# A change to a kernel

A Trainium2 kernel in raw Bass. Each change is traced through the code before it is run; then its result is given, and at the end why.

## The inputs

The reference program's inputs, by name, type and shape:

~~~text
x: float32 [8, 512, 512]
ctx_1024: float32 [8, 512, 512]
mask_BxS2_ik1: int32 [8, 512]
g_xattn: float32 [1]
g_ffn: float32 [1]
L0_xattn_Wq: float32 [512, 512]
L0_xattn_Wk: float32 [512, 512]
L0_xattn_Wv: float32 [512, 512]
L0_ffn_weight: float32 [512, 512]
L0_ffn_gate_w: float32 [8, 512]
L0_ffn_lora_U: float32 [8, 16, 512]
L0_ffn_lora_V: float32 [8, 512, 16]
~~~

## The kernel

This version passes the check below. Lines that stand in the diff are not repeated here, as marked.

~~~python
from contextlib import ExitStack
import concourse.bass as bass
from concourse import mybir
F32 = mybir.dt.float32
F32R = mybir.dt.float32r
I32 = mybir.dt.int32
ALU = mybir.AluOpType
ACT = mybir.ActivationFunctionType
AX = mybir.AxisListType
P = 128
MASK_FILL = -99999.0
LN_EPS = 1e-5
DMA = 16
def flamingo_block(nc, x, ctx_t, mask, g_xattn, g_ffn, wq, wk, wv_t, ffn_t, lora_v, out):
    B, S, D = x.shape
    E, G = 8, 16
    ER = E * G
    C = D // P
    NT = S // P
    N_FFN = D + ER + E
    HALF = D // 2
    TILES = B * NT
    assert S == D == 512 and ER == P and ffn_t.shape[1] == N_FFN and lora_v.shape[0] == ER
    with ExitStack() as stack:
        def sb(name, shape, dt=F32):
            return stack.enter_context(nc.sbuf_tensor(name, shape, dt))
        def psum(name, shape):
            return stack.enter_context(nc.psum_tensor(name, shape, F32))
        def sem(name):
            return stack.enter_context(nc.semaphore(name))
        a_hl = sb("a_hl", [P, 2, C, D], F32R)
        wv_hl = sb("wv_hl", [P, 2, C, D], F32R)
        ffn_hl = sb("ffn_hl", [P, 2, C, N_FFN], F32R)
        lora_v_hl = sb("lora_v_hl", [P, 2, D], F32R)
        xn_t_hl = sb("xn_t_hl", [P, 2, C, S], F32R)
        q_t_hl = sb("q_t_hl", [P, 2, C, S], F32R)
        ctx_t_hl = sb("ctx_t_hl", [P, 2, C, S], F32R)
        v_hl = sb("v_hl", [P, 2, NT, D], F32R)
        p_t_hl = sb("p_t_hl", [P, 2, NT, P], F32R)
        x2_t_hl = sb("x2_t_hl", [P, 2, C, P], F32R)
        tg_t_hl = sb("tg_t_hl", [P, 2, P], F32R)
        wq_hl, wk_hl = v_hl, q_t_hl
        x_in = sb("x_in", [P, NT, D])
        x_res = sb("x_res", [P, NT, D])
        xn = sb("xn", [P, NT, D])
        ctx_raw = sb("ctx_raw", [P, C, S])
        mask_raw = sb("mask_raw", [P, S], I32)
        keep = sb("keep", [P, S])
        fill = sb("fill", [P, S])
        prob = sb("prob", [P, 2, S])
        x2 = sb("x2", [P, NT, D])
        x2n = sb("x2n", [P, 2, D])
        out_sb = sb("out_sb", [P, 2, D])
        stage = sb("stage", [P, C * D])
        stage_ffn = sb("stage_ffn", [P, C * (N_FFN - D) + D])
        wq_raw, wk_raw = x2, x_res
        ident = sb("ident", [P, P])
        minus_half = sb("minus_half", [P, 1])
        gains = sb("gains", [P, 2])
        tanh_g = sb("tanh_g", [P, 2])
        ln1_stats = sb("ln1_stats", [P, NT, 6])
        ln1_mv = sb("ln1_mv", [P, NT, 2])
        ln1_ve = sb("ln1_ve", [P, NT])
        ln1_rstd = sb("ln1_rstd", [P, NT])
        ln2_stats = sb("ln2_stats", [P, 6])
        ln2_mv = sb("ln2_mv", [P, 2, 2])
        ln2_ve = sb("ln2_ve", [P, 2])
        ln2_rstd = sb("ln2_rstd", [P, 2])
        neg_max = sb("neg_max", [P, 2])
        p_sum = sb("p_sum", [P, 2])
        p_inv = sb("p_inv", [P, 2])
        p_scale = sb("p_scale", [P, 2])
        gate_neg_max = sb("gate_neg_max", [P, 2])
        gate_exp = sb("gate_exp", [P, 2, E])
        gate_sum = sb("gate_sum", [P, 2])
        gate_inv = sb("gate_inv", [P, 2])
        tg = sb("tg", [P, 2, P])
        ps_score = psum("ps_score", [P, S])
# ... lines 79 to 91 stand in the diff
        q_mm, q_hi, q_lo = sem("q_mm"), sem("q_hi"), sem("q_lo")
        xn_t_mm, xn_t_hi, xn_t_lo = sem("xn_t_mm"), sem("xn_t_hi"), sem("xn_t_lo")
        ln1_stat, ln1_aggr, xn_ready = sem("ln1_stat"), sem("ln1_aggr"), sem("xn_ready")
        x_kept = sem("x_kept")
        ln1_var, ln1_pow = sem("ln1_var"), sem("ln1_pow")
        ctx_hi, ctx_lo, mask_ready = sem("ctx_hi"), sem("ctx_lo"), sem("mask_ready")
        score_mm, score_masked, score_max, exp_done = sem("score_mm"), sem("score_masked"), sem("score_max"), sem("exp_done")
        p_t_mm, p_t_hi, p_t_lo = sem("p_t_mm"), sem("p_t_hi"), sem("p_t_lo")
        p_inverted, p_scaled = sem("p_inverted"), sem("p_scaled")
        ctx_mm, x2_ready = sem("ctx_mm"), sem("x2_ready")
        ln2_stat, ln2_aggr, ln2_var, ln2_pow, x2n_ready = (
            sem("ln2_stat"), sem("ln2_aggr"), sem("ln2_var"), sem("ln2_pow"), sem("x2n_ready"))
        x2_t_mm, x2_t_hi, x2_t_lo = sem("x2_t_mm"), sem("x2_t_hi"), sem("x2_t_lo")
        ffn_mm, gate_max, gate_exped, gate_inverted, tg_ready = (
            sem("ffn_mm"), sem("gate_max"), sem("gate_exped"), sem("gate_inverted"), sem("tg_ready"))
        tg_t_mm, tg_t_hi, tg_t_lo = sem("tg_t_mm"), sem("tg_t_hi"), sem("tg_t_lo")
        lora_mm, out_ready = sem("lora_mm"), sem("out_ready")
        def tile(b, i, back=0):
            b, i = b + (i - back) // NT, (i - back) % NT
            if isinstance(b, int) and not 0 <= b < B:
                return None
# ... lines 113 to 120 stand in the diff
            engine.wait_ge(semaphore, value)
            engine.sem_inc(waits_passed, 1)
        block = stack.enter_context(nc.Block())
        @block.sync
        def _(sp):
            def load_x(b, j):
                sp.dma_start(x_in[:, j, :], x[b, j * P:(j + 1) * P, :]).then_inc(x_loaded[j], DMA)
            def load_ctx(b):
                sp.dma_start(ctx_raw[:, :, :], ctx_t[b].rearrange("(c p) k -> p c k", p=P)).then_inc(ctx_loaded, DMA)
            def load_mask(b):
                sp.dma_start(mask_raw[:, :], mask.rearrange("(b o) s -> b o s", o=1)[b].broadcast_to([P, S])).then_inc(mask_loaded, DMA)
            def step(b, i):
                last = tile(b, i, 3)
                if last is not None:
                    sp.wait_ge(out_ready, count(*last))
                    lb, li = last
                    sp.dma_start(out[lb, li * P:(li + 1) * P, :], out_sb[:, li % 2, :]).then_inc(stored[li % 2], DMA)
                if i == 0 and tile(b, 0, -NT) is not None:
                    sp.wait_ge(ctx_lo, b + 1)
                    load_ctx(b + 1)
                    sp.wait_ge(mask_ready, 2 * (b + 1))
                    load_mask(b + 1)
                    for j in range(NT):
# ... lines 144 to 154 stand in the diff
            sp.dma_start(gains[:, 1:2], g_ffn.rearrange("(a n) -> a n", a=1).broadcast_to([P, 1])).then_inc(gain_in, DMA)
# ... lines 156 to 162 stand in the diff
                step(0, i)
            with sp.Fori(1, B - 1) as b:
                for i in range(NT):
                    step(b, i)
            for i in range(NT + 3):
                step(B - 1, i)
            for s in range(2):
                sp.wait_ge(stored[s], DMA * TILES // 2)
        @block.gpsimd
        def _(pool):
            def keep_x(b, j):
                if isinstance(b, int) and b == 0:
                    pool.wait_ge(x_loaded[j], DMA)
                else:
                    pool.wait_ge(x_loaded[j], (b + 1) * DMA)
                    wait_apart(pool, x2_ready, count(b - 1, j))
                nc.gpsimd.tensor_copy(x_res[:, j, :], x_in[:, j, :]).then_inc(x_kept, 1)
            def ln1_power(b):
                pool.wait_ge(ln1_var, b + 1)
                nc.gpsimd.tensor_tensor(ln1_rstd[:, :], ln1_ve[:, :], minus_half[:, :].broadcast_to([P, NT]), ALU.pow).then_inc(ln1_pow, 1)
            def step(b, i):
                t1 = tile(b, i, 1)
                if t1 is not None:
                    k = t1[1] % 2
                    pool.wait_ge(ln2_var, count(*t1))
                    nc.gpsimd.tensor_tensor(ln2_rstd[:, k:k + 1], ln2_ve[:, k:k + 1], minus_half[:, :], ALU.pow).then_inc(ln2_pow, 1)
                kept = tile(b, i, -(NT - 1))
                if kept is not None and not (isinstance(b, int) and b == 0 and i == 0):
                    keep_x(*kept)
                if i == 1 and tile(b, 0, -NT) is not None:
                    ln1_power(b + 1)
            nc.gpsimd.memset(ident[:, :], 0.0).then_inc(ident_zeroed, 1)
            nc.gpsimd.memset(minus_half[:, :], -0.5).then_inc(consts_ready, 1)
            pool.wait_ge(ident_zeroed, 1)
            nc.gpsimd.affine_select(out=ident[:, :], in_=ident[:, :], compare_op=ALU.not_equal, fill=1.0,
# ... lines 198 to 204 stand in the diff
                step(0, i)
            with pool.Fori(1, B - 1) as b:
                for i in range(NT):
                    step(b, i)
            for i in range(NT + 3):
                step(B - 1, i)
        @block.tensor
        def _(pe):
            def product(bank, lhs, rhs, cols, lhs_cols, k_chunks=C):
                for c in range(k_chunks):
                    for l, r in ((0, 0), (0, 1), (1, 0)):
                        mm = pe.matmul(bank, lhs[:, l, c, lhs_cols], rhs[:, r, c, cols],
                                       start=(c == 0 and l == r), stop=(c == k_chunks - 1 and l == 1))
                return mm
            def transposes(bank, tiles):
                for c, ap in enumerate(tiles):
                    mm = pe.transpose(bank[:, c * P:(c + 1) * P], ap, ident[:, :])
# ... lines 222 to 239 stand in the diff
                        pe.wait_ge(ctx_lo, b + 1)
                    if t1 is not None:
                        pe.wait_ge(score_masked, count(*t1))
# ... lines 243 to 256 stand in the diff
                        pe.wait_ge(v_lo, count(t1[0], NT - 1))
# ... lines 258 to 263 stand in the diff
                    for l, r in ((0, 0), (0, 1), (1, 0)):
                        for h in range(2):
                            mm = pe.matmul(bank[:, h, 0:HALF], tg_t_hl[:, l, :], lora_v_hl[:, r, h * HALF:(h + 1) * HALF],
                                           start=False, stop=(l == 1), skip_group_check=True)
                    mm.then_inc(lora_mm, 1)
# ... lines 269 to 335 stand in the diff
                step(0, i)
            with pe.Fori(1, B - 1) as b:
                for i in range(NT):
                    step(b, i)
            for i in range(NT + 3):
                step(B - 1, i)
        @block.scalar
        def _(act):
            def hi(ready, value, dst, src, done):
                act.wait_ge(ready, value)
# ... lines 346 to 399 stand in the diff
                for i in range(NT):
                    step(b, i)
            for i in range(NT + 3):
                step(B - 1, i)
        @block.vector
        def _(dve):
            def lo(ready, value, dst, src, high, done):
                dve.wait_ge(ready, value)
                nc.vector.tensor_tensor(dst, src, f32(high), ALU.subtract).then_inc(done, 1)
            def make_mask(b):
                dve.wait_ge(mask_loaded, (b + 1) * DMA)
                nc.vector.tensor_scalar(keep[:, :], mask_raw[:, :], 0, None, ALU.not_equal).then_inc(mask_ready, 1)
                nc.vector.tensor_scalar(fill[:, :], mask_raw[:, :], 0, MASK_FILL, ALU.is_equal, ALU.mult).then_inc(mask_ready, 1)
            def ln1_statistics(b, j):
                dve.wait_ge(x_loaded[j], (b + 1) * DMA)
                nc.vector.bn_stats(ln1_stats[:, j, :], x_in[:, j, :]).then_inc(ln1_stat, 1)
                wait_apart(dve, ln1_stat, count(b, j))
                nc.vector.bn_aggr(ln1_mv[:, j, :], ln1_stats[:, j, :]).then_inc(ln1_aggr, 1)
# ... lines 418 to 437 stand in the diff
                    dve.wait_ge(score_mm, count(*t0))
                    if i == 0:
                        dve.wait_ge(mask_ready, 2 * (b + 1))
                    nc.vector.tensor_tensor(prob[:, k, :], ps_score[:, :], keep[:, :], ALU.mult).then_inc(score_masked, 1)
                    wait_apart(dve, score_masked, count(*t0))
# ... lines 443 to 452 stand in the diff
                    dve.wait_ge(exp_done, count(*t1))
                    nc.vector.reciprocal(p_inv[:, k:k + 1], p_sum[:, k:k + 1]).then_inc(p_inverted, 1)
                    if isinstance(b1, int) and t1 == (0, 0):
                        dve.wait_ge(tanh_ready, 1)
                    dve.wait_ge(p_inverted, count(*t1))
                    nc.vector.tensor_scalar(p_scale[:, k:k + 1], p_inv[:, k:k + 1], tanh_g[:, 0:1], None, ALU.mult).then_inc(p_scaled, 1)
                    dve.wait_ge(x_kept, count(*t1))
                    dve.wait_ge(p_scaled, count(*t1))
                    dve.wait_ge(ctx_mm, count(*t1))
                    nc.vector.scalar_tensor_tensor(x2[:, i1, :], ps_ctx[:, :], p_scale[:, k:k + 1], x_res[:, i1, :],
                                                   ALU.mult, ALU.add).then_inc(x2_ready, 1)
                    dve.wait_ge(x2_ready, count(*t1))
                    nc.vector.bn_stats(ln2_stats[:, :], x2[:, i1, :]).then_inc(ln2_stat, 1)
                    wait_apart(dve, ln2_stat, count(*t1))
                    nc.vector.bn_aggr(ln2_mv[:, k, :], ln2_stats[:, :]).then_inc(ln2_aggr, 1)
                    dve.wait_ge(ln2_aggr, count(*t1))
                    nc.vector.tensor_scalar(ln2_ve[:, k:k + 1], ln2_mv[:, k, 1:2], LN_EPS, None, ALU.add).then_inc(ln2_var, 1)
                if t3 is not None:
                    b3, i3 = t3
                    dve.wait_ge(lora_mm, count(*t3))
                    before = tile(b, i, 5)
                    if before is not None:
                        dve.wait_ge(stored[i3 % 2], DMA * (before[0] * (NT // 2) + (before[1] // 2 + 1)))
                    nc.vector.scalar_tensor_tensor(out_sb[:, i3 % 2, :].rearrange("p (h n) -> p h n", h=2),
                                                   ps_ffn[i3 % 2][:, :, 0:HALF], tanh_g[:, 1:2],
                                                   x2[:, i3, :].rearrange("p (h n) -> p h n", h=2),
                                                   ALU.mult, ALU.add).then_inc(out_ready, 1)
                if t1 is not None:
                    k = t1[1] % 2
# ... lines 482 to 487 stand in the diff
                    dve.wait_ge(ffn_mm, count(*t2))
                    nc.vector.tensor_reduce(gate_neg_max[:, k:k + 1], ps_ffn[k][:, 1, n0:n0 + E], AX.X, ALU.max, negate=True).then_inc(gate_max, 1)
                    dve.wait_ge(gate_exped, count(*t2))
                    nc.vector.reciprocal(gate_inv[:, k:k + 1], gate_sum[:, k:k + 1]).then_inc(gate_inverted, 1)
                    dve.wait_ge(gate_inverted, count(*t2))
                    nc.vector.scalar_tensor_tensor(tg[:, k, :].rearrange("p (e r) -> p e r", e=E),
                                                   ps_ffn[k][:, 1, HALF:HALF + ER].rearrange("p (e r) -> p e r", e=E),
# ... lines 495 to 541 stand in the diff
                for i in range(NT):
                    step(b, i)
            for i in range(NT + 3):
                step(B - 1, i)
def kernel(x, ctx_1024, mask_BxS2_ik1, g_xattn, g_ffn, L0_xattn_Wq, L0_xattn_Wk, L0_xattn_Wv,
           L0_ffn_weight, L0_ffn_gate_w, L0_ffn_lora_U, L0_ffn_lora_V):
    import numpy as np
    import concourse.bacc as bacc
    from concourse.bass_utils import run_bass_kernel_spmd
    arr = lambda a: np.ascontiguousarray(np.asarray(a))
    E, R, D = L0_ffn_lora_U.shape
    arrays = {
        "x": arr(x),
        "ctx_t": arr(np.asarray(ctx_1024).transpose(0, 2, 1)),
        "mask": arr(mask_BxS2_ik1),
        "g_xattn": arr(g_xattn),
        "g_ffn": arr(g_ffn),
        "wq": arr(L0_xattn_Wq),
        "wk": arr(L0_xattn_Wk),
        "wv_t": arr(np.asarray(L0_xattn_Wv).T),
        "ffn_t": arr(np.concatenate([np.asarray(L0_ffn_weight), np.asarray(L0_ffn_lora_U).reshape(E * R, D),
                                     np.asarray(L0_ffn_gate_w)]).T),
        "lora_v": arr(np.asarray(L0_ffn_lora_V).transpose(0, 2, 1).reshape(E * R, -1)),
    }
    nc = bacc.Bacc("TRN2", target_bir_lowering=False, num_devices=1)
    args = [nc.dram_tensor(f"in_{n}", a.shape, mybir.dt.from_np(a.dtype), kind="ExternalInput").ap() for n, a in arrays.items()]
    out = nc.dram_tensor("out", arrays["x"].shape, F32, kind="ExternalOutput").ap()
    flamingo_block(nc, *args, out)
    r = run_bass_kernel_spmd(nc, [{f"in_{n}": a for n, a in arrays.items()}], core_ids=[0])
    return r.results[0]["out"]
~~~

## The check

Each version is built for the chip and then run in the instruction-level simulator with its race detector on. The run must end, and the outputs must be finite and agree with the reference within bounds. A version can fail by a data race, a semaphore race, a deadlock, NaN or inf, wrong values, a read of memory that it has not written, or a refusal by the build. The simulator fills memory that was never written with NaN and refuses most reads of bytes that still belong to an earlier tile.

## Change 1, to the kernel above

~~~diff
--- before.py
+++ after.py
@@ -79,13 +79,15 @@
         ps_ctx = psum("ps_ctx", [P, D])
         ps_work = [psum("ps_work0", [P, 512]), psum("ps_work1", [P, 512])]
         ps_ffn = [psum("ps_ffn0", [P, 2, 512]), psum("ps_ffn1", [P, 2, 512])]
-        wq_in, wk_in, wv_in, ffn_in, lora_in, gain_in = map(sem, ("wq_in", "wk_in", "wv_in", "ffn_in", "lora_in", "gain_in"))
+        wqk_in = [sem(f"wqk_in{c}") for c in range(C)]
+        wv_in, ffn_in, lora_in, gain_in = map(sem, ("wv_in", "ffn_in", "lora_in", "gain_in"))
         x_loaded = [sem(f"x_loaded{j}") for j in range(NT)]
         ctx_loaded, mask_loaded = sem("ctx_loaded"), sem("mask_loaded")
         stored = [sem("stored0"), sem("stored1")]
         waits_passed = sem("waits_passed")
         ident_zeroed, consts_ready = sem("ident_zeroed"), sem("consts_ready")
         tanh_ready = sem("tanh_ready")
+        wqk_hi, wqk_lo = sem("wqk_hi"), sem("wqk_lo")
         weight_hi, weight_lo = sem("weight_hi"), sem("weight_lo")
         a_mm, a_hi, a_lo = sem("a_mm"), sem("a_hi"), sem("a_lo")
         v_mm, v_hi, v_lo = sem("v_mm"), sem("v_hi"), sem("v_lo")
@@ -113,8 +115,24 @@
             return b, i
         def count(b, i):
             return b * NT + (i + 1)
-        def halves(ap):
-            return ap[:, 0], ap[:, 1]
+        WORK = (0, 1, 1, 0)
+        XN_WORK = (0, 0, 1, 1)
+        def p_t_bank(step):
+            return ps_work[WORK[step % NT]]
+        def x2_t_bank(step):
+            return ps_work[1 - WORK[step % NT]]
+        def v_bank(k):
+            return ps_work[(k + 1) % 2]
+        def q_bank(c):
+            return ps_work[c % 2]
+        def xn_t_bank(b, j):
+            if isinstance(b, int) and b == 0:
+                return (ps_score[:, :], ps_ctx[:, :], ps_ffn[0][:, 0, :], ps_ffn[0][:, 1, :])[j]
+            return ps_work[XN_WORK[j]][:, :]
+        def a_bank(m):
+            return ps_ffn[m // 2][:, m % 2, :]
+        def values_of(b):
+            return (2, 3) if isinstance(b, int) and b == 0 else (0, 1, 2, 3)
         def f32(ap):
             return ap.bitcast(F32)
         def wait_apart(engine, semaphore, value):
@@ -144,11 +162,12 @@
                         sp.wait_ge(x_kept, count(b, j))
                         sp.wait_ge(xn_ready, count(b, j))
                         load_x(b + 1, j)
-            sp.dma_start(wk_raw[:, :, :], wk.rearrange("(c p) n -> p c n", p=P)).then_inc(wk_in, DMA)
-            sp.dma_start(wq_raw[:, :, :], wq.rearrange("(c p) n -> p c n", p=P)).then_inc(wq_in, DMA)
+            for c in range(C):
+                for raw, w in ((wk_raw, wk), (wq_raw, wq)):
+                    sp.dma_start(raw[:, c, :], w[c * P:(c + 1) * P, :]).then_inc(wqk_in[c], DMA)
+            load_ctx(0)
             for j in range(NT):
                 load_x(0, j)
-            load_ctx(0)
             load_mask(0)
             sp.dma_start(stage[:, :].rearrange("p (c n) -> p c n", c=C), wv_t.rearrange("(c p) n -> p c n", p=P)).then_inc(wv_in, DMA)
             sp.dma_start(gains[:, 0:1], g_xattn.rearrange("(a n) -> a n", a=1).broadcast_to([P, 1])).then_inc(gain_in, DMA)
@@ -156,7 +175,7 @@
             sp.dma_start(stage_ffn[:, 0:C * (N_FFN - D)].rearrange("p (c n) -> p c n", c=C),
                          ffn_t[:, D:].rearrange("(c p) n -> p c n", p=P)).then_inc(lora_in, DMA)
             sp.dma_start(stage_ffn[:, C * (N_FFN - D):], lora_v).then_inc(lora_in, DMA)
-            sp.wait_ge(weight_lo, 3)
+            sp.wait_ge(weight_lo, 1)
             sp.dma_start(stage[:, :].rearrange("p (c n) -> p c n", c=C),
                          ffn_t[:, 0:D].rearrange("(c p) n -> p c n", p=P)).then_inc(ffn_in, DMA)
             for i in range(NT):
@@ -198,7 +217,7 @@
                                     base=0, pattern=[[-1, P]], channel_multiplier=1).then_inc(consts_ready, 1)
             pool.wait_ge(consts_ready, 2)
             ln1_power(0)
-            pool.wait_ge(weight_lo, 1)
+            pool.wait_ge(wqk_lo, 2 * C)
             for j in range(NT):
                 keep_x(0, j)
             for i in range(NT):
@@ -222,18 +241,24 @@
                 return mm
             def step(b, i):
                 t0, t1, t2, t3 = (tile(b, i, d) for d in range(4))
+                more = tile(b, 0, -NT) is not None
+                if i == 0:
+                    before = (q_lo, count(b, 2)), (q_lo, count(b, 3))
+                elif i == 1:
+                    before = (v_lo, count(b, 2)), (v_lo, count(b, 3))
+                elif more:
+                    before = (((tg_t_lo, tile(b, i, 4)), (xn_t_lo, (b + 1, 0))) if i == 2 else
+                              ((xn_t_lo, (b + 1, 1)), (xn_t_lo, (b + 1, 2))))
+                    before = [(s, count(*t)) for s, t in before if t is not None]
+                    before = (before[0], before[-1])
+                else:
+                    before = (tg_t_lo, count(*tile(b, i, 4))), (x2_t_lo, count(*tile(b, i, 3)))
+                    if i == 5:
+                        before = before[::-1]
                 if t1 is not None:
-                    before = tile(b, i, 4)
-                    if i == 0:
-                        pe.wait_ge(q_lo, count(b, NT - 1))
-                    elif i == 1:
-                        pe.wait_ge(v_lo, count(b, NT - 1))
-                    elif i == 3 and tile(b, 0, -NT) is not None:
-                        pe.wait_ge(xn_t_lo, count(b + 1, NT - 1))
-                    elif before is not None:
-                        pe.wait_ge(tg_t_lo, count(*before))
+                    pe.wait_ge(*before[0])
                     pe.wait_ge(exp_done, count(*t1))
-                    transposes(ps_work[0], [prob[:, t1[1] % 2, k * P:(k + 1) * P] for k in range(NT)]).then_inc(p_t_mm, 1)
+                    transposes(p_t_bank(i), [prob[:, t1[1] % 2, k * P:(k + 1) * P] for k in range(NT)]).then_inc(p_t_mm, 1)
                 if t0 is not None:
                     if i == 0:
                         pe.wait_ge(q_lo, count(b, NT - 1))
@@ -243,14 +268,15 @@
                     product(ps_score[:, :], q_t_hl, ctx_t_hl, slice(0, S), slice(i * P, (i + 1) * P)).then_inc(score_mm, 1)
                 if t2 is not None:
                     k = t2[1] % 2
+                    pe.wait_ge(*before[1])
                     pe.wait_ge(x2n_ready, count(*t2))
-                    transposes(ps_work[1], [x2n[:, k, c * P:(c + 1) * P] for c in range(C)]).then_inc(x2_t_mm, 1)
+                    transposes(x2_t_bank(i), [x2n[:, k, c * P:(c + 1) * P] for c in range(C)]).then_inc(x2_t_mm, 1)
                 if t3 is not None:
                     k = t3[1] % 2
                     if t1 is not None:
                         pe.wait_ge(p_t_lo, count(*t1))
                     pe.wait_ge(tg_ready, count(*t3))
-                    transposes(ps_work[0], [tg[:, k, :]]).then_inc(tg_t_mm, 1)
+                    transposes(p_t_bank(i), [tg[:, k, :]]).then_inc(tg_t_mm, 1)
                 if t1 is not None:
                     pe.wait_ge(p_t_lo, count(*t1))
                     if t1[1] == 0:
@@ -258,6 +284,10 @@
                     if t2 is not None:
                         pe.wait_ge(x2_ready, count(*t2))
                     product(ps_ctx[:, :], p_t_hl, v_hl, slice(0, D), slice(0, P)).then_inc(ctx_mm, 1)
+                if i in (2, 3) and more:
+                    if t2 is not None:
+                        pe.wait_ge(x2_t_lo, count(*t2))
+                    xn_transposed(b + 1, (None, None, 1, 3)[i])
                 if t3 is not None:
                     pe.wait_ge(tg_t_lo, count(*t3))
                     bank = ps_ffn[t3[1] % 2]
@@ -269,67 +299,68 @@
                 if t2 is not None:
                     pe.wait_ge(x2_t_lo, count(*t2))
                     if isinstance(t2[0], int) and t2 == (0, 0):
-                        pe.wait_ge(weight_lo, 6)
+                        pe.wait_ge(weight_lo, 4)
                     t4 = tile(b, i, 4)
                     if t4 is not None:
                         pe.wait_ge(out_ready, count(*t4))
-                    bank = ps_ffn[t2[1] % 2]
-                    for c in range(C):
-                        for l, r in ((0, 0), (0, 1), (1, 0)):
-                            ends = dict(start=(c == 0 and l == r), stop=(c == C - 1 and l == 1))
-                            pe.matmul(bank[:, 0, 0:HALF], x2_t_hl[:, l, c, :], ffn_hl[:, r, c, 0:HALF], **ends)
-                            mm = pe.matmul(bank[:, 1, 0:N_FFN - HALF], x2_t_hl[:, l, c, :], ffn_hl[:, r, c, HALF:], **ends)
-                    mm.then_inc(ffn_mm, 1)
+                    for h, cols in ((1, slice(HALF, N_FFN)), (0, slice(0, HALF))):
+                        bank = ps_ffn[t2[1] % 2][:, h, 0:cols.stop - cols.start]
+                        mm = product(bank, x2_t_hl, ffn_hl, cols, slice(0, P))
+                        if h == 1:
+                            mm.then_inc(ffn_mm, 1)
                 if i == 0:
-                    values(b)
-                if i == 2 and tile(b, 0, -NT) is not None:
-                    for j in range(NT):
-                        if j < 2:
-                            if (t2, t3)[j] is not None:
-                                pe.wait_ge((x2_t_lo, tg_t_lo)[j], count(*(t2, t3)[j]))
-                        else:
-                            pe.wait_ge(xn_t_lo, count(b + 1, j - 2))
-                        xn_transposed(b + 1, j)
-                if i == 3 and tile(b, 0, -NT) is not None:
+                    for k in values_of(b):
+                        if k >= 2:
+                            pe.wait_ge(v_lo, count(b, k - 2))
+                        elif (t2, t3)[k] is not None:
+                            pe.wait_ge((x2_t_lo, tg_t_lo)[k], count(*(t2, t3)[k]))
+                        values(k)
+                if i == 1 and more:
+                    if t2 is not None:
+                        pe.wait_ge(x2_t_lo, count(*t2))
+                    xn_transposed(b + 1, 0)
+                if i == 2 and more:
+                    if t3 is not None:
+                        pe.wait_ge(tg_t_lo, count(*t3))
+                    xn_transposed(b + 1, 2)
+                if i == 3 and more:
+                    if t3 is not None:
+                        pe.wait_ge(tg_t_lo, count(*t3))
                     pe.wait_ge(xn_t_lo, count(b + 1, NT - 1))
                     for c in range(C):
-                        if c < 2:
-                            if (t2, t3)[c] is not None:
-                                pe.wait_ge((x2_t_lo, tg_t_lo)[c], count(*(t2, t3)[c]))
-                        else:
+                        if c >= 2:
                             pe.wait_ge(q_lo, count(b + 1, c - 2))
                         queries(c)
             def xn_transposed(b, j):
                 pe.wait_ge(xn_ready, count(b, j))
-                transposes(ps_work[(j + 1) % 2], [xn[:, j, c * P:(c + 1) * P] for c in range(C)]).then_inc(xn_t_mm, 1)
+                transposes(xn_t_bank(b, j), [xn[:, j, c * P:(c + 1) * P] for c in range(C)]).then_inc(xn_t_mm, 1)
             def queries(c):
-                product(ps_work[(c + 1) % 2][:, :], a_hl, xn_t_hl, slice(0, S), slice(c * P, (c + 1) * P)).then_inc(q_mm, 1)
-            def values(b):
-                t2, t3 = tile(b, 0, 2), tile(b, 0, 3)
-                if isinstance(b, int) and b == 0:
-                    pe.wait_ge(weight_lo, 3)
-                for k in range(NT):
-                    if k < 2:
-                        if (t2, t3)[k] is not None:
-                            pe.wait_ge((x2_t_lo, tg_t_lo)[k], count(*(t2, t3)[k]))
-                    else:
-                        pe.wait_ge(v_lo, count(b, k - 2))
-                    product(ps_work[(k + 1) % 2][:, :], ctx_t_hl, wv_hl, slice(0, D), slice(k * P, (k + 1) * P)).then_inc(v_mm, 1)
-            pe.wait_ge(weight_lo, 2)
+                product(q_bank(c)[:, :], a_hl, xn_t_hl, slice(0, S), slice(c * P, (c + 1) * P)).then_inc(q_mm, 1)
+            def values(k):
+                product(v_bank(k)[:, :], ctx_t_hl, wv_hl, slice(0, D), slice(k * P, (k + 1) * P)).then_inc(v_mm, 1)
             for c in range(C):
-                if c >= 2:
-                    pe.wait_ge(a_lo, c - 1)
-                product(ps_work[(c + 1) % 2][:, :], wq_hl, wk_hl, slice(0, D), slice(c * P, (c + 1) * P)).then_inc(a_mm, 1)
+                pe.wait_ge(wqk_lo, 2 * (c + 1))
+                for m in range(C):
+                    for l, r in ((0, 0), (0, 1), (1, 0)):
+                        mm = pe.matmul(a_bank(m), wq_hl[:, l, c, m * P:(m + 1) * P], wk_hl[:, r, c, :],
+                                       start=(c == 0 and l == r), stop=(c == C - 1 and l == 1))
+                    if c == C - 1:
+                        mm.then_inc(a_mm, 1)
+            pe.wait_ge(ctx_lo, 1)
+            pe.wait_ge(weight_lo, 1)
+            values(0)
             pe.wait_ge(consts_ready, 2)
             for j in range(NT):
-                if j < 2:
-                    pe.wait_ge(a_lo, j + 3)
-                else:
-                    pe.wait_ge(xn_t_lo, j - 1)
+                if j >= 2:
+                    pe.wait_ge(a_lo, j - 1)
                 xn_transposed(0, j)
+            values(1)
+            pe.wait_ge(a_lo, C)
             pe.wait_ge(xn_t_lo, NT)
             for c in range(C):
-                if c >= 2:
+                if c < 2:
+                    pe.wait_ge(v_lo, 2 - c)
+                else:
                     pe.wait_ge(q_lo, c - 1)
                 queries(c)
             for i in range(NT):
@@ -346,54 +377,61 @@
                 nc.scalar.activation(dst, src, ACT.Copy).then_inc(done, 1)
             def step(b, i):
                 t0, t1, t2, t3 = (tile(b, i, d) for d in range(4))
+                more = tile(b, 0, -NT) is not None
                 if t1 is not None:
-                    hi(p_t_mm, count(*t1), p_t_hl[:, 0], ps_work[0][:, :], p_t_hi)
+                    hi(p_t_mm, count(*t1), p_t_hl[:, 0], p_t_bank(i)[:, :], p_t_hi)
                 if t2 is not None:
-                    hi(x2_t_mm, count(*t2), x2_t_hl[:, 0], ps_work[1][:, :], x2_t_hi)
+                    hi(x2_t_mm, count(*t2), x2_t_hl[:, 0], x2_t_bank(i)[:, :], x2_t_hi)
                 if t3 is not None:
-                    hi(tg_t_mm, count(*t3), tg_t_hl[:, 0], ps_work[0][:, 0:P], tg_t_hi)
+                    hi(tg_t_mm, count(*t3), tg_t_hl[:, 0], p_t_bank(i)[:, 0:P], tg_t_hi)
                 if t0 is not None:
                     k = i % 2
                     act.wait_ge(score_max, count(*t0))
                     nc.scalar.activation(prob[:, k, :], prob[:, k, :], ACT.Exp, bias=neg_max[:, k:k + 1], scale=-1.0,
                                          accum_out=p_sum[:, k:k + 1]).then_inc(exp_done, 1)
-                if i == 3 and tile(b, 0, -NT) is not None:
+                if i == 3 and more:
                     act.wait_ge(score_mm, count(b, i))
                     hi(ctx_loaded, (b + 2) * DMA, ctx_t_hl[:, 0], ctx_raw[:, :, :], ctx_hi)
+                if i in (2, 3) and more:
+                    xn_t_high(b + 1, (None, None, 1, 3)[i])
                 if t2 is not None:
                     k = t2[1] % 2
                     act.wait_ge(gate_max, count(*t2))
                     nc.scalar.activation(gate_exp[:, k, :], ps_ffn[k][:, 1, N_FFN - HALF - E:N_FFN - HALF], ACT.Exp,
                                          bias=gate_neg_max[:, k:k + 1], accum_out=gate_sum[:, k:k + 1]).then_inc(gate_exped, 1)
                 if i == 0:
-                    for k in range(NT):
-                        hi(v_mm, count(b, k), v_hl[:, 0, k, :], ps_work[(k + 1) % 2][:, :], v_hi)
-                if i == 2 and tile(b, 0, -NT) is not None:
-                    for j in range(NT):
-                        xn_t_high(b + 1, j)
-                if i == 3 and tile(b, 0, -NT) is not None:
+                    for k in values_of(b):
+                        v_high(b, k)
+                if i in (1, 2) and more:
+                    xn_t_high(b + 1, (None, 0, 2)[i])
+                if i == 3 and more:
                     for c in range(C):
                         q_high(b + 1, c)
+            def v_high(b, k):
+                hi(v_mm, count(b, k), v_hl[:, 0, k, :], v_bank(k)[:, :], v_hi)
             def xn_t_high(b, j):
                 hi(xn_t_mm, count(b, j), xn_t_hl[:, 0, :, j * P:(j + 1) * P],
-                   ps_work[(j + 1) % 2][:, :].rearrange("p (c n) -> p c n", c=C), xn_t_hi)
+                   xn_t_bank(b, j).rearrange("p (c n) -> p c n", c=C), xn_t_hi)
             def q_high(b, c):
-                hi(q_mm, count(b, c), q_t_hl[:, 0, c, :], ps_work[(c + 1) % 2][:, :], q_hi)
-            hi(wk_in, DMA, wk_hl[:, 0], wk_raw[:, :, :], weight_hi)
-            hi(wq_in, DMA, wq_hl[:, 0], wq_raw[:, :, :], weight_hi)
+                hi(q_mm, count(b, c), q_t_hl[:, 0, c, :], q_bank(c)[:, :], q_hi)
             for c in range(C):
-                hi(a_mm, c + 1, a_hl[:, 0, c, :], ps_work[(c + 1) % 2][:, :], a_hi)
+                hi(wqk_in[c], 2 * DMA, wk_hl[:, 0, c, :], wk_raw[:, c, :], wqk_hi)
+                nc.scalar.activation(wq_hl[:, 0, c, :], wq_raw[:, c, :], ACT.Copy).then_inc(wqk_hi, 1)
+            hi(ctx_loaded, DMA, ctx_t_hl[:, 0], ctx_raw[:, :, :], ctx_hi)
+            act.wait_ge(gain_in, 2 * DMA)
+            nc.scalar.activation(tanh_g[:, :], gains[:, :], ACT.Tanh).then_inc(tanh_ready, 1)
+            hi(wv_in, DMA, wv_hl[:, 0], stage[:, :].rearrange("p (c n) -> p c n", c=C), weight_hi)
+            for m in range(C):
+                hi(a_mm, m + 1, a_hl[:, 0, m, :], a_bank(m), a_hi)
+            v_high(0, 0)
             for j in range(NT):
                 xn_t_high(0, j)
-            hi(ctx_loaded, DMA, ctx_t_hl[:, 0], ctx_raw[:, :, :], ctx_hi)
-            hi(wv_in, DMA, wv_hl[:, 0], stage[:, :].rearrange("p (c n) -> p c n", c=C), weight_hi)
-            for c in range(C):
-                q_high(0, c)
-            act.wait_ge(gain_in, 2 * DMA)
-            nc.scalar.activation(tanh_g[:, :], gains[:, :], ACT.Tanh).then_inc(tanh_ready, 1)
+            v_high(0, 1)
             hi(lora_in, 2 * DMA, ffn_hl[:, 0, :, D:], stage_ffn[:, 0:C * (N_FFN - D)].rearrange("p (c n) -> p c n", c=C), weight_hi)
             nc.scalar.activation(lora_v_hl[:, 0], stage_ffn[:, C * (N_FFN - D):], ACT.Copy, scale=1.0 / G).then_inc(weight_hi, 1)
             hi(ffn_in, DMA, ffn_hl[:, 0, :, 0:D], stage[:, :].rearrange("p (c n) -> p c n", c=C), weight_hi)
+            for c in range(C):
+                q_high(0, c)
             for i in range(NT):
                 step(0, i)
             with act.Fori(1, B - 1) as b:
@@ -418,20 +456,20 @@
             def ln1_variance(b):
                 dve.wait_ge(ln1_aggr, count(b, NT - 1))
                 nc.vector.tensor_scalar(ln1_ve[:, :], ln1_mv[:, :, 1], LN_EPS, None, ALU.add).then_inc(ln1_var, 1)
-            def ln1_normalise(b):
+            def ln1_normalise(b, tiles):
                 dve.wait_ge(ln1_pow, b + 1)
-                for j in range(NT):
+                for j in tiles:
                     nc.vector.tensor_scalar(xn[:, j, :], x_in[:, j, :], ln1_mv[:, j, 0:1], ln1_rstd[:, j:j + 1],
                                             ALU.subtract, ALU.mult).then_inc(xn_ready, 1)
             def xn_t_low(b, j):
                 lo(xn_t_hi, count(b, j), xn_t_hl[:, 1, :, j * P:(j + 1) * P],
-                   ps_work[(j + 1) % 2][:, :].rearrange("p (c n) -> p c n", c=C), xn_t_hl[:, 0, :, j * P:(j + 1) * P], xn_t_lo)
+                   xn_t_bank(b, j).rearrange("p (c n) -> p c n", c=C), xn_t_hl[:, 0, :, j * P:(j + 1) * P], xn_t_lo)
             def q_low(b, c):
-                lo(q_hi, count(b, c), q_t_hl[:, 1, c, :], ps_work[(c + 1) % 2][:, :], q_t_hl[:, 0, c, :], q_lo)
+                lo(q_hi, count(b, c), q_t_hl[:, 1, c, :], q_bank(c)[:, :], q_t_hl[:, 0, c, :], q_lo)
             def step(b, i):
                 t0, t1, t2, t3 = (tile(b, i, d) for d in range(4))
                 if t1 is not None:
-                    lo(p_t_hi, count(*t1), p_t_hl[:, 1].rearrange("p k n -> p (k n)"), ps_work[0][:, :],
+                    lo(p_t_hi, count(*t1), p_t_hl[:, 1].rearrange("p k n -> p (k n)"), p_t_bank(i)[:, :],
                        p_t_hl[:, 0].rearrange("p k n -> p (k n)"), p_t_lo)
                 if t0 is not None:
                     k = i % 2
@@ -443,10 +481,13 @@
                     nc.vector.tensor_tensor_reduce(prob[:, k, :], prob[:, k, :], fill[:, :], -1.0, 3.0e38, ALU.add, ALU.min,
                                                    neg_max[:, k:k + 1]).then_inc(score_max, 1)
                 if t2 is not None:
-                    lo(x2_t_hi, count(*t2), x2_t_hl[:, 1].rearrange("p k n -> p (k n)"), ps_work[1][:, :],
+                    lo(x2_t_hi, count(*t2), x2_t_hl[:, 1].rearrange("p k n -> p (k n)"), x2_t_bank(i)[:, :],
                        x2_t_hl[:, 0].rearrange("p k n -> p (k n)"), x2_t_lo)
                 if t3 is not None:
-                    lo(tg_t_hi, count(*t3), tg_t_hl[:, 1], ps_work[0][:, 0:P], tg_t_hl[:, 0], tg_t_lo)
+                    lo(tg_t_hi, count(*t3), tg_t_hl[:, 1], p_t_bank(i)[:, 0:P], tg_t_hl[:, 0], tg_t_lo)
+                more = tile(b, 0, -NT) is not None
+                if i == 1 and more:
+                    ln1_normalise(b + 1, (0, 1))
                 if t1 is not None:
                     b1, i1 = t1
                     k = i1 % 2
@@ -482,6 +523,8 @@
                     dve.wait_ge(ln2_pow, count(*t1))
                     nc.vector.tensor_scalar(x2n[:, k, :], x2[:, t1[1], :], ln2_mv[:, k, 0:1], ln2_rstd[:, k:k + 1],
                                             ALU.subtract, ALU.mult).then_inc(x2n_ready, 1)
+                if i in (2, 3) and more:
+                    xn_t_low(b + 1, (None, None, 1, 3)[i])
                 if t2 is not None:
                     k = t2[1] % 2
                     n0 = N_FFN - HALF - E
@@ -495,47 +538,48 @@
                                                    gate_inv[:, k:k + 1],
                                                    gate_exp[:, k, :].rearrange("p (e r) -> p e r", r=1).broadcast_to([P, E, G]),
                                                    ALU.mult, ALU.mult).then_inc(tg_ready, 1)
-                more = tile(b, 0, -NT) is not None
                 if i == 0:
-                    for k in range(NT):
-                        lo(v_hi, count(b, k), v_hl[:, 1, k, :], ps_work[(k + 1) % 2][:, :], v_hl[:, 0, k, :], v_lo)
-                if i == 0 and more:
-                    ln1_statistics(b + 1, 0)
-                    ln1_statistics(b + 1, 1)
+                    for k in values_of(b):
+                        v_low(b, k)
+                    if more:
+                        for j in range(NT):
+                            ln1_statistics(b + 1, j)
+                        ln1_variance(b + 1)
                 if i == 1 and more:
-                    ln1_statistics(b + 1, 2)
-                    ln1_statistics(b + 1, 3)
-                    ln1_variance(b + 1)
-                    ln1_normalise(b + 1)
-                if i == 2 and more:
-                    for j in range(NT):
-                        xn_t_low(b + 1, j)
+                    ln1_normalise(b + 1, (2, 3))
+                if i in (1, 2) and more:
+                    xn_t_low(b + 1, (None, 0, 2)[i])
                 if i == 3 and more:
                     make_mask(b + 1)
                     lo(ctx_hi, b + 2, ctx_t_hl[:, 1], ctx_raw[:, :, :], ctx_t_hl[:, 0], ctx_lo)
                     for c in range(C):
                         q_low(b + 1, c)
+            def v_low(b, k):
+                lo(v_hi, count(b, k), v_hl[:, 1, k, :], v_bank(k)[:, :], v_hl[:, 0, k, :], v_lo)
+            for c in range(C):
+                lo(wqk_hi, 2 * c + 1, wk_hl[:, 1, c, :], wk_raw[:, c, :], wk_hl[:, 0, c, :], wqk_lo)
+                lo(wqk_hi, 2 * c + 2, wq_hl[:, 1, c, :], wq_raw[:, c, :], wq_hl[:, 0, c, :], wqk_lo)
+            lo(ctx_hi, 1, ctx_t_hl[:, 1], ctx_raw[:, :, :], ctx_t_hl[:, 0], ctx_lo)
             for j in range(NT):
                 ln1_statistics(0, j)
             ln1_variance(0)
-            ln1_normalise(0)
-            lo(weight_hi, 1, wk_hl[:, 1], wk_raw[:, :, :], wk_hl[:, 0], weight_lo)
-            lo(weight_hi, 2, wq_hl[:, 1], wq_raw[:, :, :], wq_hl[:, 0], weight_lo)
-            for c in range(C):
-                lo(a_hi, c + 1, a_hl[:, 1, c, :], ps_work[(c + 1) % 2][:, :], a_hl[:, 0, c, :], a_lo)
+            make_mask(0)
+            lo(weight_hi, 1, wv_hl[:, 1], stage[:, :].rearrange("p (c n) -> p c n", c=C), wv_hl[:, 0], weight_lo)
+            ln1_normalise(0, range(NT))
+            for m in range(C):
+                lo(a_hi, m + 1, a_hl[:, 1, m, :], a_bank(m), a_hl[:, 0, m, :], a_lo)
+            v_low(0, 0)
             for j in range(NT):
                 xn_t_low(0, j)
-            make_mask(0)
-            lo(ctx_hi, 1, ctx_t_hl[:, 1], ctx_raw[:, :, :], ctx_t_hl[:, 0], ctx_lo)
-            lo(weight_hi, 3, wv_hl[:, 1], stage[:, :].rearrange("p (c n) -> p c n", c=C), wv_hl[:, 0], weight_lo)
+            v_low(0, 1)
+            lo(weight_hi, 2, ffn_hl[:, 1, :, D:], stage_ffn[:, 0:C * (N_FFN - D)].rearrange("p (c n) -> p c n", c=C),
+               ffn_hl[:, 0, :, D:], weight_lo)
+            dve.wait_ge(weight_hi, 3)
+            nc.vector.scalar_tensor_tensor(lora_v_hl[:, 1], stage_ffn[:, C * (N_FFN - D):], 1.0 / G, f32(lora_v_hl[:, 0]),
+                                           ALU.mult, ALU.subtract).then_inc(weight_lo, 1)
+            lo(weight_hi, 4, ffn_hl[:, 1, :, 0:D], stage[:, :].rearrange("p (c n) -> p c n", c=C), ffn_hl[:, 0, :, 0:D], weight_lo)
             for c in range(C):
                 q_low(0, c)
-            lo(weight_hi, 4, ffn_hl[:, 1, :, D:], stage_ffn[:, 0:C * (N_FFN - D)].rearrange("p (c n) -> p c n", c=C),
-               ffn_hl[:, 0, :, D:], weight_lo)
-            dve.wait_ge(weight_hi, 5)
-            nc.vector.scalar_tensor_tensor(lora_v_hl[:, 1], stage_ffn[:, C * (N_FFN - D):], 1.0 / G, f32(lora_v_hl[:, 0]),
-                                           ALU.mult, ALU.subtract).then_inc(weight_lo, 1)
-            lo(weight_hi, 6, ffn_hl[:, 1, :, 0:D], stage[:, :].rearrange("p (c n) -> p c n", c=C), ffn_hl[:, 0, :, 0:D], weight_lo)
             for i in range(NT):
                 step(0, i)
             with dve.Fori(1, B - 1) as b:
~~~

### Trace

1. Hunks in diff order.
 - Semaphores: `wqk_in[c]`, `wqk_hi`, `wqk_lo` replace `wq_in`, `wk_in`.
 - Bank helpers over `ps_work`, `ps_score`, `ps_ctx`, `ps_ffn`; `values_of`.
 - SP: wq/wk load in four chunks, `load_ctx(0)` moves earlier, the `stage` reuse waits `weight_lo` 1.
 - Pool: `keep_x(0, j)` now waits `wqk_lo, 2 * C`; nothing else on that queue.
 - PE: `before` pairs, alternating banks, xn transposes spread over steps 1 to 3, gate half of ffn first, new prologue.
 - ACT: the same moves and a reordered prologue.
 - DVE: `ln1_normalise(b, tiles)` split in two, its first half moved up in step 1; statistics and variance moved to step 0; reordered prologue.

2. Chunked weights. `wqk_in[c]` gets two DMAs of 16, and ACT waits `2 * DMA` = 32, so only the full sum passes. ACT alone raises `wqk_hi`, to 8; DVE waits 1 to 8 and raises `wqk_lo` to 8. PE waits 2, 4, 6, 8. The Trainium skill's DMA page says that only the full count means landed, which these waits honour. Pool writes `x_res` (alias `wk_raw`) after `wqk_lo` 8, when both its readers are done.

3. Prologue banks. The A groups sit in `ps_ffn` banks 0 to 3, one group per bank, `start` only at c=0 with (0,0). `xn_transposed(0, j)` uses ps_score, ps_ctx, then `ps_ffn[0]` halves after `a_lo` 1 and 2, which free a_bank 0 and 1. `values(0)` takes ps_work1 and `values(1)` ps_work0, both fresh. Queries c=0 waits `v_lo` 2 (bank 0), c=1 `v_lo` 1 (bank 1). V writes into `v_hl`, alias `wq_hl`: `v_high(0, 0)` follows `v_mm` 1, issued on PE after all A matmuls, and the Trainium skill's TensorE page says matmuls complete in program order. Nothing left open here.

4. Prologue waits for a cycle. DVE's `ln1_normalise(0, ...)` needs `ln1_pow` 1; Pool's `ln1_power(0)` needs `ln1_var` 1 and comes before Pool's `wqk_lo` wait. DVE's wv `lo` needs ACT's `weight_hi` 1, which needs gains and wv, all issued by SP before its `weight_lo` 1 wait. The ffn DMA then releases ACT and DVE for queries. The prologue finishes, with `ln1_pow` = 1.

5. Ordinary step banks. At i=0 p_t goes to bank 0 after `q_lo` 3 and x2_t to bank 1 after `q_lo` 4; values wait x2_t_lo and tg_t_lo. At i=1 p_t goes to bank 1 after `v_lo(b,2)`. On b=0, i=1, t2 is None, so the x2_t wait is skipped: is bank 0 still holding values(3) when xn_t 0 enters it? The ctx product there waits `pe.wait_ge(v_lo, count(t1[0], NT - 1))` = 4 first, so it is free. At i=2, x2_t in bank 0 waits xn_t_lo (b+1,0); at i=3, p_t in bank 0 waits xn_t_lo (b+1,1) and x2_t in bank 1 waits (b+1,2). The banks are consistent. In the tail, i=5 swaps `before`: x2_t in bank 0 waits `tg_t_lo` of step 4, which used bank 0.

6. ffn halves. `ffn_mm` rises after the h=1 product, while h=0 fills a separate bank. Gate reads touch h=1 only; lora adds later follow `tg_t_lo`. No bank is shared at once.

7. Statistics at step 0. DVE waits `x_loaded[j]` at (b+2)*16 for all j. For b=0, Pool's `keep_x(0, 0..3)` ran in the prologue, so SP's `x_kept` waits up to 4 and `xn_ready` up to 4 are met and SP loads batch 1. For b≥1, `keep_x(b, 3)` needs `x2_ready` count(b-1,3), which DVE raises in its t1 block before the statistics. `ln1_variance(1)` therefore raises `ln1_var` to 2 in step (0,0).

8. First normalise of batch 1. In DVE step (0,1) the moved line is `if i == 1 and more: ln1_normalise(b + 1, (0, 1))`, placed after the tg `lo` and before `if t1 is not None: b1, i1 = t1`. Inside, `dve.wait_ge(ln1_pow, b + 1)` with argument 1 demands `ln1_pow` ≥ 2. Which instruction supplies the second increment? Only Pool's `ln1_power(1)`, called at `if i == 1 and tile(b, 0, -NT) is not None: ln1_power(b + 1)`.

9. Pool up to that call. Step (0,0): t1 None; `kept` is excluded by the b==0, i==0 test. Step (0,1): t1 = (0,0), so the first instruction is `pool.wait_ge(ln2_var, count(*t1))`, value 1. Then comes `keep_x(1, 0)`, which waits `x2_ready` count(0,0) = 1, and only then `ln1_power(1)`. All these lines are printed and the diff leaves their order alone.

10. Who raises `ln2_var` to 1 and `x2_ready` to 1? Both are in DVE's t1 block: `scalar_tensor_tensor(x2...)` and `tensor_scalar(ln2_ve...)`. With t1 = (0,0) that block runs in step (0,1), behind the normalise wait. In step (0,0) t1 is None, so both counts are 0. DVE waits for `ln1_pow` 2; Pool waits for `ln2_var` 1 and afterwards `x2_ready` 1. Each queue is in order, so neither passes. The cycle closes.

11. Could this be avoided by timing? No: the counts are fixed by program order, `more` is true at b=0 because the kernel runs batch 0, a loop from 1 and batch B-1. In the former order, `ln1_normalise` stood after the t1 block, so Pool was released first. The same cycle would exist for every b with a following batch: Pool waits `ln2_var` 4b+1 and DVE `ln1_pow` b+2.

12. Weighing. Races in banks and aliases closed in steps 2 to 6, and no operand is new to its engine. The certain fault on every schedule is the DVE/Pool cycle in step (0,1), met before any output is stored. The forecast is that the run stops with DVE at `ln1_pow` 2 and Pool at `ln2_var` 1.

Verdict before the run: it deadlocks (chance of passing: 3 in 100).

### Result

The version deadlocked.

~~~text
DeadlockException: Deadlock detected!
simulate(): machine quiescent with 30 timeline(s) still parked — deadlock:
  core 0 I-1755: parked on SemWait { wait: SyncWait { sync_type: semaphore, id: 133, ant_name: Some("xn_t_mm"), wait_mode: sem_ge_imm, wait_value: Some(5), wait_reg: None }, receive_overhead_ns: 8 }
  core 0 I-2091: parked on SemWait { wait: SyncWait { sync_type: semaphore, id: 141, ant_name: Some("ln1_pow"), wait_mode: sem_ge_imm, wait_value: Some(2), wait_reg: None }, receive_overhead_ns: 7 }
[cut]
~~~

## Trying a fix

Steps 8 to 10 found it: I-2091 is DVE's `ln1_pow` 2 wait. I-1755 is ACT's `xn_t_mm` 5 wait downstream; the message is cut before Pool. `ln1_power(b + 1)` must precede Pool's `ln2_var` wait, which keeps the early normalise. No other printed place shows the slip.

~~~diff
--- before.py
+++ after.py
@@ -201,4 +201,6 @@
                 nc.gpsimd.tensor_tensor(ln1_rstd[:, :], ln1_ve[:, :], minus_half[:, :].broadcast_to([P, NT]), ALU.pow).then_inc(ln1_pow, 1)
             def step(b, i):
+                if i == 1 and tile(b, 0, -NT) is not None:
+                    ln1_power(b + 1)
                 t1 = tile(b, i, 1)
                 if t1 is not None:
@@ -209,6 +211,4 @@
                 if kept is not None and not (isinstance(b, int) and b == 0 and i == 0):
                     keep_x(*kept)
-                if i == 1 and tile(b, 0, -NT) is not None:
-                    ln1_power(b + 1)
             nc.gpsimd.memset(ident[:, :], 0.0).then_inc(ident_zeroed, 1)
             nc.gpsimd.memset(minus_half[:, :], -0.5).then_inc(consts_ready, 1)
~~~

DVE raises `ln1_var` to b+2 at the end of step (b, 0), so Pool can raise `ln1_pow` to b+2 before it needs anything from DVE's step (b, 1). The earlier write of `ln1_rstd` still follows the old normalise: the statistics wait on `x_loaded`, whose load waits on `xn_ready`. Counts and space stay the same. The main risk is a race in the alternating banks or the loop that the deadlock hid; the printed waits appear to cover those banks. Chance of passing: 86 in 100.

The patched version passed the check.

The run confirms that the cycle is gone and that no check fails behind it; the patched version was not run on a chip. The patch cures the fault and keeps the early normalise. It gives up no order that Pool could have used: the `ln2_var` and `x2_ready` counts that Pool's step 1 waits for are raised in Vector's step (b, 1), and Vector has already issued `ln1_variance(b + 1)` in step (b, 0). Calling `ln1_power(b + 1)` after `keep_x` in Pool's step 0 would give the same order of Pool instructions.

## Why change 1 failed

The rule comes from the code: a queue passes a wait only after every earlier wait on it. The Trainium skill's overview gives each engine its own instruction stream, synchronised only through semaphores, so a chip would hang too (not run). Before the change, the place of the t1 block ahead of the normalise on Vector's queue protected these lines, although Pool computed the power last in its step.

The trace in hindsight. The forecast of a deadlock was right. Step 10 decided it, joining the wait found in step 8 to the Pool order in step 9.

Step 1 is false in "statistics and variance moved to step 0": tiles 0 and 1 already had their statistics there, and only tiles 2 and 3 and the variance moved. Nothing later rests on it. Step 12 is false as worded in "no operand is new to its engine": in the prologue ScalarE's `xn_t_high(0, 0)` and `xn_t_high(0, 1)` now read `ps_score` and `ps_ctx`, which no ScalarE line read before; the verdict does not rest on it.

The patched version keeps the banks and aliases of steps 2 to 6, which supports their closing in the simulator. No second fault showed.

To carry over. When a wait is moved earlier on one engine's queue, find the instruction that raises it, list every wait ahead of that instruction on its own queue, and check that none depends on work now behind the moved wait.
